# A change to a kernel

A Trainium2 kernel in Tile for eight cores. Each change is traced through the code before it is run; then its result is given, and at the end why.

## The inputs

From the reference program:

~~~python
kernel_name = 'mk_vit_tower_d1_tok_img1024_r4_73d1cf'
~~~

The reference program's inputs, by name, type and shape, before any split over the cores:

~~~text
x: bfloat16 [16, 3, 256, 256]
L0_tok_scharr: bfloat16 [2, 1, 3, 3]
L0_attn_w_qkv: bfloat16 [3072, 256]
L0_attn_w_out: bfloat16 [256, 1024]
L0_ffn_sim_matrix: bfloat16 [256, 16]
L0_ffn_gates: bfloat16 [16]
L0_ffn_q_proj: bfloat16 [16, 256, 128]
L0_ffn_k_proj: bfloat16 [16, 256, 128]
L0_ffn_v_proj: bfloat16 [16, 256, 128]
L0_ffn_o_proj: bfloat16 [16, 128, 256]
~~~

## The kernel

This version passes the check below.

~~~python
import math
import ml_dtypes
import numpy as np
import concourse.bass as bass
import concourse.tile as tile
from concourse import mybir
BF = mybir.dt.bfloat16
F32 = mybir.dt.float32
F32R = mybir.dt.float32r
A = mybir.AluOpType
AF = mybir.ActivationFunctionType
AX = mybir.AxisListType.X
PSUM = bass.MemoryType.PSUM
NI = 2
GRAY = (0.2989, 0.587, 0.114)
def input_shard_spec():
    return {"x": (("core_a", "core_b", "hbm"), None, None, None)}
def _tables():
    p = np.arange(128)
    j = p % 32
    inv = 1.0 / 10000.0 ** (2.0 * j / 64.0)
    ang = (np.arange(256, dtype=np.float32)[None, :] * inv[:, None].astype(np.float32)).astype(np.float32)
    cos, sin = np.cos(ang), np.sin(ang)
    rope = np.concatenate([cos, -sin, sin], axis=1).astype(np.float32)
    mask = np.zeros((128, 320), np.float32)
    c1 = np.arange(128)[None, :] - p[:, None]
    c0 = np.arange(192)[None, :] - p[:, None]
    mask[:, 0:128] = (c1 >= 0) & (c1 <= 64)
    mask[:, 128:320] = (c0 >= 0) & (c0 <= 64)
    diag = np.zeros((128, 3, 130), np.float32)
    for dy in range(3):
        diag[p, dy, p + 2 - dy] = 1.0
    return rope, mask, diag.reshape(128, 390)
def kernel(tc, ins, outs):
    nc = tc.nc
    out = outs[0]
    x_d, sch_d = ins["x"], ins["L0_tok_scharr"]
    wqkv_d, wout_d = ins["L0_attn_w_qkv"], ins["L0_attn_w_out"]
    sim_d, gates_d = ins["L0_ffn_sim_matrix"], ins["L0_ffn_gates"]
    rope_np, mask_np, diag_np = _tables()
    bf = ml_dtypes.bfloat16
    rope_t = nc.inline_tensor(rope_np.astype(bf), name="rope_tab")
    mask_t = nc.inline_tensor(mask_np.astype(bf), name="mask_tab")
    diag_t = nc.inline_tensor(np.concatenate([diag_np, np.eye(128)], axis=1).astype(bf), name="diag_tab")
    with (
        tc.tile_pool(name="const", bufs=1) as cp,
        tc.tile_pool(name="work", bufs=2) as wp,
        tc.tile_pool(name="small", bufs=4) as sp,
        tc.tile_pool(name="ps_s", bufs=1, space=PSUM) as pS,
        tc.tile_pool(name="ps_a", bufs=2, space=PSUM) as pA,
        tc.tile_pool(name="ps_b", bufs=2, space=PSUM) as pB,
        tc.tile_pool(name="ps_f", bufs=2, space=PSUM) as pF,
    ):
        ectx = tc.tile_pool(name="early", bufs=1)
        ep = ectx.__enter__()
        xin = [ep.tile([128, 2, 3, 256], BF, name=f"x{i}") for i in range(NI)]
        def loadx(i, r, eng):
            eng.dma_start(out=xin[i][:, r, :, :], in_=x_d[i, :, r * 128:(r + 1) * 128, :].rearrange("c p w -> p c w"))
        sch = cp.tile([128, 18], BF, name="sch")
        diag = cp.tile([128, 518], BF, name="diag")
        warm = cp.tile([128, 512], BF, name="warm")
        nc.gpsimd.memset(warm[:], 0.0)
        wj = cp.tile([128, 1], F32, name="wj")
        nc.scalar.activation(out=wj[:], in_=warm[:, 0:1], func=AF.Exp)
        wps = pF.tile([128, 512], F32, name="mm")
        for _ in range(15):
            nc.tensor.matmul(wps[:], lhsT=warm[:, 0:128], rhs=warm[:], start=True, stop=True)
        nc.sync.dma_start(out=diag[:], in_=diag_t[:, :])
        nc.sync.dma_start(out=sch[:], in_=sch_d[:, :, :, :].rearrange("o i a b -> (o i a b)").partition_broadcast(128))
        loadx(0, 0, nc.sync)
        loadx(0, 1, nc.sync)
        sim = cp.tile([128, 2, 16], BF, name="sim")
        nc.sync.dma_start(out=sim[:], in_=sim_d[:, :].rearrange("(p a) e -> p a e", a=2))
        gts = cp.tile([128, 16], BF, name="gts")
        nc.sync.dma_start(out=gts[:], in_=gates_d[:].partition_broadcast(128))
        idb = diag[:, 390:518]
        wnat = ep.tile([128, 24, 256], BF, name="wnat")
        for q in range(3):
            nc.sync.dma_start(out=wnat[:, q * 8:(q + 1) * 8, :], in_=wqkv_d[q * 1024:(q + 1) * 1024, :].rearrange("(b p) c -> p b c", p=128))
        rope = cp.tile([128, 3, 256], BF, name="rope")
        nc.sync.dma_start(out=rope[:].rearrange("p a b -> p (a b)"), in_=rope_t[:, :])
        mask = cp.tile([128, 320], BF, name="mask")
        nc.sync.dma_start(out=mask[:], in_=mask_t[:, :])
        for r in range(2):
            loadx(1, r, nc.sync)
        wonat = ep.tile([128, 2, 1024], BF, name="wonat")
        nc.sync.dma_start(out=wonat[:], in_=wout_d[:, :].rearrange("(b p) c -> p b c", p=128))
        mw = []
        for nm in ("q", "k", "v"):
            t = cp.tile([128, 16, 2, 128], BF, name=f"mw{nm}")
            nc.sync.dma_start(out=t[:].rearrange("p e a h -> p e (a h)"), in_=ins[f"L0_ffn_{nm}_proj"][:, :, :].rearrange("e (p a) h -> p e (a h)", a=2))
            mw.append(t)
        ow = cp.tile([128, 16, 256], BF, name="ow")
        nc.sync.dma_start(out=ow[:], in_=ins["L0_ffn_o_proj"][:, :, :].rearrange("e h c -> h e c"))
        mh = cp.tile([128, 16], F32, name="mh")
        nc.gpsimd.memset(mh[:], -0.5)
        zbs = []
        for o in range(2):
            zb = ep.tile([128, 3, 384], F32R, name=f"zb{o}")
            nc.gpsimd.memset(zb[:, :, 0:127].bitcast(F32), 0.0)
            nc.gpsimd.memset(zb[:, :, 257:384].bitcast(F32), 0.0)
            zbs.append(zb)
        grays = []
        for i in range(NI):
            g = ep.tile([128, 2, 258], F32R, name=f"gray{i}")
            nc.gpsimd.memset(g[:, :, 0:1].bitcast(F32), 0.0)
            nc.gpsimd.memset(g[:, :, 257:258].bitcast(F32), 0.0)
            grays.append(g)
        pt = []
        for b in range(4):
            t = cp.tile([128, 2, 384], BF, name=f"pt{b}")
            nc.gpsimd.memset(t[:, :, 320:384], 0.0)
            pt.append(t)
        vt = []
        for i in range(NI):
            t = cp.tile([128, 2, 16, 65], BF, name=f"vt{i}")
            nc.gpsimd.memset(t[:, :, :, 64:65], 1.0)
            vt.append(t)
        onesf = cp.tile([128, 128], F32, name="onesf")
        nc.gpsimd.memset(onesf[:], 1.0)
        idf = cp.tile([128, 128], F32, name="idf")
        nc.gpsimd.tensor_copy(idf[:], idb)
        s18 = cp.tile([128, 18], F32, name="s18")
        nc.vector.tensor_scalar(out=s18[:], in0=sch[:], scalar1=0.5, scalar2=None, op0=A.mult)
        def bands(o):
            for dx in range(3):
                k = o * 3 + dx
                sc = [s18[:, o * 9 + dy * 3 + dx:o * 9 + dy * 3 + dx + 1] for dy in range(3)]
                t1 = sp.tile([128, 130], F32, name="bt1")
                nc.scalar.activation(out=t1[:], in_=diag[:, 0:130], func=AF.Copy, scale=sc[0])
                t2 = sp.tile([128, 130], F32, name="bt2")
                nc.vector.scalar_tensor_tensor(out=t2[:], in0=diag[:, 130:260], scalar=sc[1], in1=t1[:], op0=A.mult, op1=A.add)
                nc.vector.scalar_tensor_tensor(out=zbs[o][:, dx, 127:257], in0=diag[:, 260:390], scalar=sc[2], in1=t2[:], op0=A.mult, op1=A.add)
        snr = cp.tile([128, 2, 16], F32R, name="snr")
        sig = cp.tile([128, 16], F32, name="sig")
        def router_consts():
            simq = sp.tile([128, 2, 16], F32, name="simq")
            nc.vector.tensor_tensor(out=simq[:], in0=sim[:], in1=sim[:], op=A.mult)
            cs = pF.tile([128, 16], F32, name="mm")
            for cc in range(2):
                nc.tensor.matmul(cs[:], lhsT=onesf[:], rhs=simq[:, cc, :], start=cc == 0, stop=cc == 1)
            csx = sp.tile([128, 16], F32, name="csx")
            nc.vector.tensor_scalar(out=csx[:], in0=cs[:], scalar1=1e-24, scalar2=None, op0=A.max)
            csr = sp.tile([128, 16], F32, name="csr")
            nc.gpsimd.tensor_tensor(out=csr[:], in0=csx[:], in1=mh[:], op=A.pow)
            nc.vector.tensor_tensor(out=snr[:], in0=sim[:], in1=csr[:].unsqueeze(1).to_broadcast([128, 2, 16]), op=A.mult)
            sg = sp.tile([128, 16], F32, name="sg")
            nc.scalar.activation(out=sg[:], in_=gts[:], func=AF.Exp, scale=-1.0)
            sg1 = sp.tile([128, 16], F32, name="sg1")
            nc.vector.tensor_scalar(out=sg1[:], in0=sg[:], scalar1=1.0, scalar2=None, op0=A.add)
            nc.vector.reciprocal(out=sig[:], in_=sg1[:])
        def gray(i):
            xi, g = xin[i], grays[i]
            g0 = ep.tile([128, 2, 256], F32, name="g0", bufs=2)
            nc.scalar.mul(g0[:], xi[:, :, 0, :], GRAY[0])
            g1 = ep.tile([128, 2, 256], F32, name="g1", bufs=2)
            nc.vector.scalar_tensor_tensor(out=g1[:], in0=xi[:, :, 1, :], scalar=GRAY[1], in1=g0[:], op0=A.mult, op1=A.add)
            nc.vector.scalar_tensor_tensor(out=g[:, :, 1:257], in0=xi[:, :, 2, :], scalar=GRAY[2], in1=g1[:], op0=A.mult, op1=A.add)
        def conv(i, pool):
            g = grays[i]
            ab = ep.tile([128, 2, 2, 256], F32, name="ab", bufs=2)
            for o in range(2):
                e = pool.tile([128, 2, 256], F32, name="mm")
                for dx in range(3):
                    nc.tensor.matmul(e[:, :, :], lhsT=zbs[o][:, dx, 128:256], rhs=g[:, :, dx:dx + 256], start=dx == 0, stop=False)
                for dx in range(3):
                    nc.tensor.matmul(e[:, 0, :], lhsT=zbs[o][:, dx, 0:128], rhs=g[:, 1, dx:dx + 256], start=False, stop=False)
                    nc.tensor.matmul(e[:, 1, :], lhsT=zbs[o][:, dx, 256:384], rhs=g[:, 0, dx:dx + 256], start=False, stop=dx == 2)
                nc.scalar.activation(out=ab[:, o, :, :], in_=e[:, :, :], func=AF.Abs)
            h = cp.tile([128, 2, 256], F32, name=f"h{i}")
            nc.vector.tensor_tensor(out=h[:], in0=ab[:, 0], in1=ab[:, 1], op=A.add)
            return h
        def stats(h, r, mv):
            st = sp.tile([128, 6], F32, name="st")
            nc.vector.bn_stats(out=st[:], in_=h[:, r, :])
            nc.vector.bn_aggr(out=mv[:, r, :], in_=st[:])
        def ln1(i, h, pool):
            mv = sp.tile([128, 2, 2], F32, name="mv")
            for r in range(2):
                stats(h, r, mv)
            vv = sp.tile([128, 2], F32, name="vv")
            nc.vector.tensor_scalar(out=vv[:], in0=mv[:, :, 1], scalar1=1.0 + 1e-6, scalar2=1e-11, op0=A.mult, op1=A.add)
            rs = sp.tile([128, 2], F32, name="rs")
            nc.gpsimd.tensor_tensor(out=rs[:], in0=vv[:], in1=mh[:, 0:2], op=A.pow)
            xn = wp.tile([128, 2, 256], BF, name="xn")
            for r in range(2):
                nc.vector.tensor_scalar(out=xn[:, r, :], in0=h[:, r, :], scalar1=mv[:, r, 0:1], scalar2=rs[:, r:r + 1], op0=A.subtract, op1=A.mult)
            tp = pool.tile([128, 2, 256], BF, name="mm")
            for r in range(2):
                for cc in range(2):
                    nc.tensor.transpose(tp[:, cc, r * 128:(r + 1) * 128], xn[:, r, cc * 128:(cc + 1) * 128], idb)
            xT = cp.tile([128, 2, 256], BF, name=f"xT{i}")
            nc.vector.tensor_copy(xT[:], tp[:])
            return xT
        wT = cp.tile([128, 2, 3072], BF, name="wT")
        woT = cp.tile([128, 8, 256], BF, name="woT")
        def evac(k, dst, src):
            if k % 2 == 0:
                nc.vector.tensor_copy(dst, src)
            else:
                nc.scalar.copy(dst, src)
        def wtrans(q):
            for cc in range(2):
                tp = pF.tile([128, 8, 128], BF, name="mm")
                for b in range(8):
                    nc.tensor.transpose(tp[:, b, :], wnat[:, q * 8 + b, cc * 128:(cc + 1) * 128], idb)
                if q == 2:
                    for u in range(2):
                        evac(cc, wT[:, cc, q * 1024 + u * 512:q * 1024 + (u + 1) * 512], tp[:, u * 4:(u + 1) * 4, :].rearrange("p a b -> p (a b)"))
                else:
                    for hf in range(2):
                        evac(cc, wT[:, cc, q * 1024:(q + 1) * 1024].rearrange("p (g h j d) -> p h g j d", h=2, j=4, g=4)[:, hf],
                             tp[:].rearrange("p (g b) (j h d) -> p h g (b j) d", j=2, h=2, g=4)[:, hf])
        def wotrans():
            for u in range(2):
                tp = pF.tile([128, 4, 256], BF, name="mm")
                for b in range(4):
                    for cc in range(2):
                        nc.tensor.transpose(tp[:, b, cc * 128:(cc + 1) * 128], wonat[:, cc, (u * 4 + b) * 128:(u * 4 + b + 1) * 128], idb)
                for v in range(2):
                    evac(u, woT[:, u * 4 + v * 2:u * 4 + v * 2 + 2, :], tp[:, v * 2:v * 2 + 2, :])
        def vproj(i, xT, pool):
            V = vt[i]
            for kb in range(2):
                for u in range(2):
                    vp = pool.tile([128, 512], F32, name="mm")
                    for cc in range(2):
                        nc.tensor.matmul(vp[:], lhsT=xT[:, cc, kb * 128:(kb + 1) * 128], rhs=wT[:, cc, 2048 + u * 512:2048 + (u + 1) * 512], start=cc == 0, stop=cc == 1)
                    nc.scalar.copy(V[:, kb, u * 8:(u + 1) * 8, 0:64], vp[:].rearrange("p (a b) -> p a b", a=8))
        hs, xTs = [None] * NI, [None] * NI
        bands(0)
        gray(0)
        bands(1)
        hs[0] = conv(0, pA)
        router_consts()
        wtrans(0)
        wtrans(1)
        xTs[0] = ln1(0, hs[0], pB)
        wtrans(2)
        npt = [0]
        def proj_qk(i, g):
            xT = xTs[i]
            raw = wp.tile([128, 2, 2, 256], BF, name="raw")
            for w in range(2):
                qp = pA.tile([128, 2, 256], F32, name="mm")
                for hf in range(2):
                    for cc in range(2):
                        lh = wT[:, cc, w * 1024 + g * 256 + hf * 128:w * 1024 + g * 256 + hf * 128 + 128]
                        nc.tensor.matmul(qp[:, hf, :], lhsT=lh, rhs=xT[:, cc, :], start=cc == 0, stop=cc == 1)
                nc.scalar.copy(raw[:, w], qp[:])
            t1 = wp.tile([128, 2, 2, 256], BF, name="rt1")
            nc.vector.tensor_tensor(out=t1[:].rearrange("p w h t -> p (w h) t"), in0=raw[:].rearrange("p w h t -> p (w h) t"), in1=rope[:, 0:1, :].to_broadcast([128, 4, 256]), op=A.mult)
            t2 = wp.tile([128, 2, 2, 256], BF, name="rt2")
            nc.vector.tensor_tensor(out=t2[:], in0=raw[:, :, ::-1, :], in1=rope[:, 1:3, :].unsqueeze(1).to_broadcast([128, 2, 2, 256]), op=A.mult)
            qk = wp.tile([128, 2, 2, 256], BF, name="qk")
            nc.vector.tensor_tensor(out=qk[:], in0=t1[:], in1=t2[:], op=A.add)
            return qk
        def att(i, g, qk):
            V, aT = vt[i], aTs[i]
            aos = []
            for u in range(2):
                S = pS.tile([128, 2, 512], F32, name="S")
                for blk in range(2):
                    for hf in range(2):
                        for jj in range(2):
                            j = 2 * u + jj
                            pr = slice(32 * j, 32 * j + 32)
                            if blk == 0:
                                nc.tensor.matmul(S[:, jj, 128:320], lhsT=qk[pr, 1, hf, 0:128], rhs=qk[pr, 0, hf, 0:192], start=hf == 0, stop=hf == 1)
                            else:
                                nc.tensor.matmul(S[:, jj, 0:128], lhsT=qk[pr, 1, hf, 128:256], rhs=qk[pr, 0, hf, 128:256], start=hf == 0, stop=hf == 1)
                P = pt[npt[0] % 4]
                npt[0] += 1
                nc.scalar.activation(out=P[:, :, 0:320], in_=S[:, :, 0:320], func=AF.Exp, scale=0.125)
                nc.vector.tensor_tensor(out=P[:, :, 0:320], in0=P[:, :, 0:320], in1=mask[:].unsqueeze(1).to_broadcast([128, 2, 320]), op=A.mult)
                pv = pB.tile([128, 2, 2, 65], F32, name="mm")
                for jj in range(2):
                    hd = g * 4 + u * 2 + jj
                    nc.tensor.matmul(pv[:, 0, jj, :], lhsT=P[:, jj, 128:256], rhs=V[:, 0, hd, :], start=True, stop=True)
                    nc.tensor.matmul(pv[:, 1, jj, :], lhsT=P[:, jj, 256:384], rhs=V[:, 0, hd, :], start=True, stop=False)
                    nc.tensor.matmul(pv[:, 1, jj, :], lhsT=P[:, jj, 0:128], rhs=V[:, 1, hd, :], start=False, stop=True)
                rd = sp.tile([128, 2, 2], F32, name="rd")
                nc.vector.reciprocal(out=rd[:], in_=pv[:, :, :, 64])
                ao = wp.tile([128, 2, 2, 64], BF, name="ao", bufs=4)
                nc.vector.tensor_tensor(out=ao[:], in0=pv[:, :, :, 0:64], in1=rd[:].unsqueeze(3).to_broadcast([128, 2, 2, 64]), op=A.mult)
                aos.append(ao)
            tp = pB.tile([128, 2, 256], BF, name="mm")
            for u in range(2):
                for qb in range(2):
                    nc.tensor.transpose(tp[:, u, qb * 128:(qb + 1) * 128], aos[u][:, qb].rearrange("p a b -> p (a b)"), idb)
            nc.scalar.copy(aT[:, g * 2:g * 2 + 2, :], tp[:])
        def oproj(i, aT, pool):
            h1 = cp.tile([128, 2, 256], F32, name=f"h1{i}")
            for qb in range(2):
                op_ = pool.tile([128, 256], F32, name="mm")
                for b in range(8):
                    nc.tensor.matmul(op_[:], lhsT=aT[:, b, qb * 128:(qb + 1) * 128], rhs=woT[:, b, :], start=b == 0, stop=b == 7)
                nc.vector.tensor_tensor(out=h1[:, qb, :], in0=op_[:], in1=hs[i][:, qb, :], op=A.add)
            return h1
        aTs = [wp.tile([128, 8, 256], BF, name="aT") for _ in range(NI)]
        qk = {}
        qk[0, 0] = proj_qk(0, 0)
        vproj(0, xTs[0], pB)
        qk[0, 1] = proj_qk(0, 1)
        att(0, 0, qk[0, 0])
        qk[0, 2] = proj_qk(0, 2)
        att(0, 1, qk[0, 1])
        gray(1)
        hs[1] = conv(1, pF)
        qk[0, 3] = proj_qk(0, 3)
        att(0, 2, qk[0, 2])
        wotrans()
        xTs[1] = ln1(1, hs[1], pF)
        ectx.__exit__(None, None, None)
        lctx = tc.tile_pool(name="late", bufs=2, reuse_waits="tile")
        lp_ = lctx.__enter__()
        fin = cp.tile([128, NI * 2, 256], BF, name="fin")
        def router(i, h1, T):
            mv = sp.tile([128, 2, 2], F32, name="mv")
            for r in range(2):
                stats(h1, r, mv)
            ve = sp.tile([128, 2], F32, name="ve")
            nc.vector.tensor_scalar(out=ve[:], in0=mv[:, :, 1], scalar1=1e-5, scalar2=None, op0=A.add)
            r2 = sp.tile([128, 2], F32, name="r2")
            nc.gpsimd.tensor_tensor(out=r2[:], in0=ve[:], in1=mh[:, 0:2], op=A.pow)
            xl = wp.tile([128, 2, 256], F32, name="xl")
            for r in range(2):
                nc.vector.tensor_scalar(out=xl[:, r, :], in0=h1[:, r, :], scalar1=mv[:, r, 0:1], scalar2=r2[:, r:r + 1], op0=A.subtract, op1=A.mult)
            n2 = sp.tile([128, 2], F32, name="n2")
            nc.vector.tensor_tensor(out=n2[:], in0=r2[:], in1=r2[:], op=A.mult)
            n3 = sp.tile([128, 2], F32, name="n3")
            nc.vector.scalar_tensor_tensor(out=n3[:], in0=mv[:, :, 1], scalar=256.0, in1=n2[:], op0=A.mult, op1=A.mult)
            n4 = sp.tile([128, 2], F32, name="n4")
            nc.vector.tensor_scalar(out=n4[:], in0=n3[:], scalar1=1e-24, scalar2=None, op0=A.max)
            iv = sp.tile([128, 2], F32, name="iv")
            nc.gpsimd.tensor_tensor(out=iv[:], in0=n4[:], in1=mh[:, 0:2], op=A.pow)
            tp = T("t").tile([128, 2, 256], F32, name="mm")
            for r in range(2):
                for cc in range(2):
                    nc.tensor.transpose(tp[:, cc, r * 128:(r + 1) * 128], xl[:, r, :].rearrange("p (c a) -> p c a", a=2)[:, :, cc], idf[:])
            xr = wp.tile([128, 2, 256], F32R, name="xr")
            nc.vector.tensor_copy(xr[:], tp[:])
            xb = wp.tile([128, 2, 256], BF, name="xb")
            nc.scalar.copy(xb[:], tp[:])
            lp = T("t").tile([128, 2, 16], F32, name="mm")
            for r in range(2):
                for cc in range(2):
                    nc.tensor.matmul(lp[:, r, :], lhsT=xr[:, cc, r * 128:(r + 1) * 128], rhs=snr[:, cc, :], start=cc == 0, stop=cc == 1)
            lg = sp.tile([128, 2, 16], F32, name="lg")
            t8 = sp.tile([128, 2, 8], F32, name="t8")
            for r in range(2):
                nc.vector.scalar_tensor_tensor(out=lg[:, r, :], in0=lp[:, r, :], scalar=iv[:, r:r + 1], in1=sig[:], op0=A.mult, op1=A.subtract)
                nc.vector.max(out=t8[:, r, :], in_=lg[:, r, :])
            gm = sp.tile([128, 2], F32, name="gm")
            nc.vector.tensor_scalar(out=gm[:], in0=t8[:, :, 0], scalar1=0.0, scalar2=None, op0=A.max)
            ina = sp.tile([128, 2], F32, name="ina")
            nc.vector.tensor_scalar(out=ina[:], in0=t8[:, :, 0], scalar1=0.0, scalar2=None, op0=A.is_le)
            df = sp.tile([128, 2, 16], F32, name="df")
            for r in range(2):
                nc.vector.tensor_scalar(out=df[:, r, :], in0=lg[:, r, :], scalar1=0.0, scalar2=gm[:, r:r + 1], op0=A.max, op1=A.subtract)
            ex = sp.tile([128, 2, 16], F32, name="ex")
            nc.scalar.activation(out=ex[:], in_=df[:], func=AF.Exp)
            fb = sp.tile([128, 2, 16], F32, name="fb")
            for r in range(2):
                nc.vector.tensor_scalar(out=fb[:, r, :], in0=lg[:, r, :], scalar1=t8[:, r, 1:2], scalar2=ina[:, r:r + 1], op0=A.is_ge, op1=A.mult)
            mk = sp.tile([128, 2, 16], F32, name="mk")
            nc.vector.scalar_tensor_tensor(out=mk[:], in0=lg[:], scalar=0.0, in1=fb[:], op0=A.is_gt, op1=A.max)
            em = sp.tile([128, 2, 16], F32, name="em")
            nc.vector.tensor_tensor(out=em[:], in0=ex[:], in1=mk[:], op=A.mult)
            se = sp.tile([128, 2], F32, name="se")
            nc.vector.tensor_reduce(out=se[:], in_=em[:], axis=AX, op=A.add)
            ri = sp.tile([128, 2], F32, name="ri")
            nc.vector.reciprocal(out=ri[:], in_=se[:])
            wb = sp.tile([128, 2, 16], BF, name="wb")
            nc.vector.tensor_tensor(out=wb[:], in0=em[:], in1=ri[:].unsqueeze(2).to_broadcast([128, 2, 16]), op=A.mult)
            return xb, wb
        def moe(i, h1, xb, wb, T, send):
            WB = lp_.tile([128, 16, 256], BF, name="WB")
            zs = [lp_.tile([128, 8, 2, 256], BF, name="zz", bufs=4) for _ in range(2)]
            accs = {}
            def proj(w, e):
                if w not in accs:
                    accs[w] = T(f"acc{w}").tile([128, 256], F32, name="mm")
                for cc in range(2):
                    nc.tensor.matmul(accs[w][:], lhsT=mw[w][:, e, cc, :], rhs=zs[e // 8][:, e % 8, cc, :], start=e == 0 and cc == 0, stop=e == 15 and cc == 1)
            qkT = [None] * 3
            def pevac(w):
                qkT[w] = wp.tile([128, 256], F32R if w < 2 else BF, name=f"qk{w}")
                nc.scalar.copy(qkT[w][:], accs[w][:])
            both = T("two")
            for e2 in range(8):
                bp = T("bp").tile([128, 2, 256], F32, name="mm")
                for ee in range(2):
                    for r in range(2):
                        e = e2 * 2 + ee
                        nc.tensor.matmul(bp[:, ee, r * 128:(r + 1) * 128], lhsT=wb[:, r, e:e + 1].to_broadcast([128, 128]), rhs=idb, start=True, stop=True)
                nc.scalar.copy(WB[:, e2 * 2:e2 * 2 + 2, :], bp[:])
                for ee in range(2):
                    e = e2 * 2 + ee
                    nc.vector.tensor_tensor(out=zs[e // 8][:, e % 8], in0=xb[:], in1=WB[:, e:e + 1, :].to_broadcast([128, 2, 256]), op=A.mult)
                    if both:
                        proj(0, e)
                        proj(1, e)
            yield
            for w in range(3):
                if w == 2 or not both:
                    for e in range(16):
                        proj(w, e)
                pevac(w)
            yield
            sc = 1.0 / math.sqrt(128.0)
            Ss, Ps, rss, PTs, oTs = [], [], [], [], []
            for r in range(2):
                S = T("t").tile([128, 256], F32, name="mm")
                nc.tensor.matmul(S[:], lhsT=qkT[0][:, r * 128:(r + 1) * 128], rhs=qkT[1][:], start=True, stop=True)
                Ss.append(S)
            for r in range(2):
                mx = sp.tile([128, 1], F32, name="mx")
                nc.vector.tensor_reduce(out=mx[:], in_=Ss[r][:], axis=AX, op=A.max)
                nb = sp.tile([128, 1], F32, name="nb")
                nc.vector.tensor_scalar(out=nb[:], in0=mx[:], scalar1=-sc, scalar2=None, op0=A.mult)
                P = wp.tile([128, 256], BF, name="P")
                su = sp.tile([128, 1], F32, name="su")
                nc.scalar.activation(out=P[:], in_=Ss[r][:], func=AF.Exp, scale=sc, bias=nb[:], accum_out=su[:])
                rs = sp.tile([128, 1], F32, name="rsu")
                nc.vector.reciprocal(out=rs[:], in_=su[:])
                Ps.append(P)
                rss.append(rs)
            tv = T("t").tile([128, 2, 128], BF, name="mm")
            for kb in range(2):
                nc.tensor.transpose(tv[:, kb, :], qkT[2][:, kb * 128:(kb + 1) * 128], idb)
            vv = wp.tile([128, 2, 128], BF, name="vv2")
            nc.vector.tensor_copy(vv[:], tv[:])
            for r in range(2):
                tp2 = T("t").tile([128, 2, 128], BF, name="mm")
                for kb in range(2):
                    nc.tensor.transpose(tp2[:, kb, :], Ps[r][:, kb * 128:(kb + 1) * 128], idb)
                PT = wp.tile([128, 2, 128], BF, name="PT")
                nc.vector.tensor_copy(PT[:], tp2[:])
                op2 = T("t").tile([128, 128], F32, name="mm")
                for kb in range(2):
                    nc.tensor.matmul(op2[:], lhsT=vv[:, kb, :], rhs=PT[:, kb, :], start=kb == 0, stop=kb == 1)
                oT = wp.tile([128, 128], BF, name="oT")
                nc.vector.tensor_copy(oT[:], op2[:])
                oTs.append(oT)
            yield
            oe = lp_.tile([128, 16, 256], BF, name="oe", tag="zz", bufs=4)
            for r in range(2):
                rc = slice(r * 128, (r + 1) * 128)
                for u in range(4):
                    nc.vector.tensor_tensor(out=oe[:, u * 4:u * 4 + 4, rc], in0=WB[:, u * 4:u * 4 + 4, rc], in1=oTs[r][:].unsqueeze(1).to_broadcast([128, 4, 128]), op=A.mult)
                f = T("f").tile([128, 256], F32, name="mm")
                for e in range(16):
                    nc.tensor.matmul(f[:], lhsT=oe[:, e, rc], rhs=ow[:, e, :], start=e == 0, stop=e == 15)
                nc.vector.scalar_tensor_tensor(out=fin[:, i * 2 + r, :], in0=f[:], scalar=rss[r][:], in1=h1[:, r, :], op0=A.mult, op1=A.add)
                send(i, r)
        class Banks:
            def __init__(self, table):
                self.table, self.n = table, {}
            def __call__(self, key):
                seq = self.table.get(key, self.table["t"])
                if not isinstance(seq, list):
                    return seq
                self.n[key] = self.n.get(key, -1) + 1
                return seq[self.n[key] % len(seq)]
        T0 = Banks({"t": [pF], "two": False})
        T1 = Banks({"t": [pA, pB], "acc0": [pA], "acc1": [pA], "acc2": [pB], "bp": [pB], "two": True})
        every = [cp.tile([128, 8, 2 * 256], BF, name="ev0"), cp.tile([128, 8, 256], BF, name="ev1"), cp.tile([128, 8, 256], BF, name="ev2")]
        ov = out[:, :, :].rearrange("(s i) (t p) c -> i p s t c", i=NI, p=128)
        with tc.collective(replica_groups=[list(range(8))], shared_outs=[e[:] for e in every], sems=3) as cc_:
            def send(i, r):
                if i == 0 and r == 0:
                    return
                k = 0 if i == 0 else 1 + r
                src = fin[:, 0:2, :].rearrange("p a c -> p (a c)") if i == 0 else fin[:, 2 + r, :]
                n = cc_.remote_dma_broadcast_einops(every[k][:], src, remote_sem=cc_.sems[k], repeat="R p f -> S p R f")
                cc_.wait_inc(cc_.sems[k], n, acquire=[every[k][:]])
                if i == 0:
                    for t in range(2):
                        nc.sync.dma_start(out=ov[0][:, :, t, :], in_=every[0][:, :, t * 256:(t + 1) * 256])
                else:
                    nc.sync.dma_start(out=ov[1][:, :, r, :], in_=every[k][:])
            att(0, 3, qk[0, 3])
            h10 = oproj(0, aTs[0], pB)
            xb0, wb0 = router(0, h10, T0)
            qk[1, 0] = proj_qk(1, 0)
            vproj(1, xTs[1], pB)
            qk[1, 1] = proj_qk(1, 1)
            att(1, 0, qk[1, 0])
            m0 = moe(0, h10, xb0, wb0, T0, send)
            next(m0)
            qk[1, 2] = proj_qk(1, 2)
            att(1, 1, qk[1, 1])
            qk[1, 3] = proj_qk(1, 3)
            att(1, 2, qk[1, 2])
            att(1, 3, qk[1, 3])
            h11 = oproj(1, aTs[1], pB)
            xb1, wb1 = router(1, h11, T1)
            m1 = moe(1, h11, xb1, wb1, T1, send)
            next(m1)
            next(m0)
            next(m0)
            next(m1)
            next(m1)
            list(m0)
            list(m1)
        lctx.__exit__(None, None, None)
~~~

## The check

Each version is built for the chip and then run in the instruction-level simulator with its race detector on. The run must end, and the outputs must be finite and agree with the reference within bounds. A version can fail by a data race, a semaphore race, a deadlock, NaN or inf, wrong values, a read of memory that it has not written, or a refusal by the build. The simulator fills memory that was never written with NaN and refuses most reads of bytes that still belong to an earlier tile. Tile gives a tile its slot at its first write; tiles of one tag take their slots in the order in which the code first writes them, while other ready work may be reordered; a deadlock over slots is found when the kernel is built. The race detector takes semaphore waits and drains, with what follows from them, as order. Queue order serves between TensorE's matmuls and transposes, except in the row-tile case below; on another engine it does not order a compute instruction's write after an earlier compute instruction's read, whatever the distance. It also counts as data races, when nothing orders them, two engines on one PSUM bank and 32-partition quadrant, reads included; two matmuls from different row tiles of one tiling mode into one bank and quadrant; and two Pool instructions in which different Q7 cores both read or both write the same 16 partitions, the cores being counted from each operand's start partition. A wait on an engine's compute instruction covers its earlier compute instructions. Most reads of SBUF or PSUM bytes last written under another tensor's name are refused, padding included.

## Change 1, to the kernel above

~~~diff
--- before.py
+++ after.py
@@ -126,9 +126,9 @@
             for dx in range(3):
                 k = o * 3 + dx
                 sc = [s18[:, o * 9 + dy * 3 + dx:o * 9 + dy * 3 + dx + 1] for dy in range(3)]
-                t1 = sp.tile([128, 130], F32, name="bt1")
+                t1 = ep.tile([128, 130], F32, name="bt1", bufs=3)
                 nc.scalar.activation(out=t1[:], in_=diag[:, 0:130], func=AF.Copy, scale=sc[0])
-                t2 = sp.tile([128, 130], F32, name="bt2")
+                t2 = ep.tile([128, 130], F32, name="bt2", bufs=3)
                 nc.vector.scalar_tensor_tensor(out=t2[:], in0=diag[:, 130:260], scalar=sc[1], in1=t1[:], op0=A.mult, op1=A.add)
                 nc.vector.scalar_tensor_tensor(out=zbs[o][:, dx, 127:257], in0=diag[:, 260:390], scalar=sc[2], in1=t2[:], op0=A.mult, op1=A.add)
         snr = cp.tile([128, 2, 16], F32R, name="snr")
@@ -252,7 +252,7 @@
             nc.vector.tensor_tensor(out=t1[:].rearrange("p w h t -> p (w h) t"), in0=raw[:].rearrange("p w h t -> p (w h) t"), in1=rope[:, 0:1, :].to_broadcast([128, 4, 256]), op=A.mult)
             t2 = wp.tile([128, 2, 2, 256], BF, name="rt2")
             nc.vector.tensor_tensor(out=t2[:], in0=raw[:, :, ::-1, :], in1=rope[:, 1:3, :].unsqueeze(1).to_broadcast([128, 2, 2, 256]), op=A.mult)
-            qk = wp.tile([128, 2, 2, 256], BF, name="qk")
+            qk = wp.tile([128, 2, 2, 256], BF, name="qk", bufs=3)
             nc.vector.tensor_tensor(out=qk[:], in0=t1[:], in1=t2[:], op=A.add)
             return qk
         def att(i, g, qk):
@@ -302,15 +302,18 @@
         qk[0, 0] = proj_qk(0, 0)
         vproj(0, xTs[0], pB)
         qk[0, 1] = proj_qk(0, 1)
+        gray(1)
+        hs[1] = conv(1, pF)
         att(0, 0, qk[0, 0])
+        xTs[1] = ln1(1, hs[1], pF)
         qk[0, 2] = proj_qk(0, 2)
         att(0, 1, qk[0, 1])
-        gray(1)
-        hs[1] = conv(1, pF)
         qk[0, 3] = proj_qk(0, 3)
         att(0, 2, qk[0, 2])
+        qk[1, 0] = proj_qk(1, 0)
+        att(0, 3, qk[0, 3])
+        vproj(1, xTs[1], pF)
         wotrans()
-        xTs[1] = ln1(1, hs[1], pF)
         ectx.__exit__(None, None, None)
         lctx = tc.tile_pool(name="late", bufs=2, reuse_waits="tile")
         lp_ = lctx.__enter__()
@@ -480,23 +483,20 @@
                         nc.sync.dma_start(out=ov[0][:, :, t, :], in_=every[0][:, :, t * 256:(t + 1) * 256])
                 else:
                     nc.sync.dma_start(out=ov[1][:, :, r, :], in_=every[k][:])
-            att(0, 3, qk[0, 3])
+            qk[1, 1] = proj_qk(1, 1)
             h10 = oproj(0, aTs[0], pB)
+            att(1, 0, qk[1, 0])
             xb0, wb0 = router(0, h10, T0)
-            qk[1, 0] = proj_qk(1, 0)
-            vproj(1, xTs[1], pB)
-            qk[1, 1] = proj_qk(1, 1)
-            att(1, 0, qk[1, 0])
-            m0 = moe(0, h10, xb0, wb0, T0, send)
-            next(m0)
             qk[1, 2] = proj_qk(1, 2)
             att(1, 1, qk[1, 1])
             qk[1, 3] = proj_qk(1, 3)
             att(1, 2, qk[1, 2])
             att(1, 3, qk[1, 3])
             h11 = oproj(1, aTs[1], pB)
+            m0 = moe(0, h10, xb0, wb0, T0, send)
             xb1, wb1 = router(1, h11, T1)
             m1 = moe(1, h11, xb1, wb1, T1, send)
+            next(m0)
             next(m1)
             next(m0)
             next(m0)
~~~

### Trace

1. Hunks in order:
 - `bt1`, `bt2` move from pool `small` (4 slots) to `early`, `bufs=3`.
 - Tag `qk` in `work` goes from 2 slots to 3.
 - `gray(1)`, `conv(1, pF)` and `ln1(1, ..., pF)` move forward around `att(0,0)`; `proj_qk(1,0)`, `att(0,3)` and `vproj(1, ..., pF)` move ahead of `wotrans()` and the early pool's exit.
 - In the collective, `proj_qk(1,1)` precedes `oproj(0)`, `att(1,0)` precedes `router(0)`, and `moe(0)` with its first `next(m0)` moves after `oproj(1)`, the `next` after `router(1)` and the creation of `m1`.

2. Does the SBUF still fit? Bytes per partition, padded to 32:
 - `const`: 98112 (mw 24576, every 16384, wT 12288, vt 8320, ow 8192, pt 6144, the rest 22208).
 - `work`: 49664, of which `qk` is 3×2048.
 - `small`: without bt, 1888×4 = 7552.
 - `early`: x 6144, wnat 12288, wonat 4096, zb 9216, gray 4160, g0 4096, g1 4096, ab 8192, bt 6×544 = 3264; sum 55552.
 - Total 210880. The Trainium skill gives about 208 KiB usable, so about 1,900 remain. The net growth is 2048 + 3264 − 4352 = 960. `late` needs 2×8192 + 4×8192 = 49152, below the 55552 that `early` vacates. It fits.

3. Do six `bt1` tiles deadlock on three slots? `bands(0)` takes 0, 1, 2; `bands(1)` takes 0, 1, 2 again. Each `t1` is last read by the Vector line that writes `t2`, and each `t2` by the line that writes `zbs[o][:, dx, 127:257]`. Neither consumer needs a later tile, so a slot always frees. Both are fully written, 130 columns, before reading. Their bytes may later belong to `WB` or `zz`; those are written whole before being read, and `early` exits after all bt accesses have been traced, like those of `g0` and `ab`.

4. Is any `qk` slot overwritten while live? Write order: 00, 01, 02, 03, 10, 11, 12, 13, slots 0,1,2,0,1,2,0,1. Tile 03 takes the slot of 00, whose `att(0,0)` precedes it; 10 takes 01's after `att(0,1)`; 11 takes 02's after `att(0,2)`; 12 takes 03's after `att(0,3)`; 13 takes 10's after `att(1,0)`. Every release is earlier in code, so no cycle.

5. Are moved values defined in time? `hs[1]` is set before `att(0,0)`, and `xTs[1]` directly after it, before `proj_qk(1,0)`. `vt[1]` is filled by `vproj(1)` before `att(1,0)`; its ones column comes from the memset. `woT` is written by `wotrans()` before `oproj(0)`, and `aTs[0]` is complete after `att(0,3)`. The two `aT` tiles have two slots. `xin`, `zbs`, `grays` and `wonat` are all read before the exit. All reads have writers.

6. Do PSUM slots form a cycle? Banks: pS 2, pA 2, pB 2, pF 2, total 8. pF now sees conv's two `e` tiles (Abs frees each), ln1's `tp`, four `vp`, two wotrans `tp`, the router(0) tiles, then m0's `bp`. Each is evacuated by its own next instruction. `att` in pB takes pv, pv, tp; the third needs only the first pv's `ao`. `oproj(0)` releases both `op_` tiles through its add. `vp` is [128,512] F32, one bank. No holder waits on a later tile.

7. Does S suffer across row tiles? `pr = slice(32*j, ...)` with j = 2u+jj puts one row tile in each bank per u; the next u reuses S only after the Exp has read it. The P rotation keeps its sequence 0,1,2,3, as att order per image is unchanged. The order between different att calls is data tracked.

8. Does the moved generator starve? `wb0`, `xb0` and `h10` live across `router(1)`: `xb` has two slots, `wb` four, h10 is const. The `zz` order is m0's two, m1's two, then oe of m0. That oe needs m0's first z, last read by the proj in the second `next(m0)`, earlier in code. m1 holds both pA slots for acc0 and acc1 and takes `bp` from pB, while m0 uses pF only. `pevac` frees pA before m1's later tiles need it. The banks of `T1` are drawn in the former order, since `T0` has its own counter.

9. Sends: `list(m0)` still precedes `list(m1)`, and the semaphore lines are untouched, so the remote writes keep their order and destinations.

10. Forecast: no fault found. The riskiest new access is late-pool reuse over the bt bytes together with the close space total; step 3's ordering and step 2's about 1,900 spare bytes close them. A pass is expected.

Verdict before the run: it passes the check (chance of passing: 87 in 100).

### Result

The version passed the check.

## Why change 1 passed

A near version deadlocked:

~~~text
concourse.bass_interp.DeadlockException: Deadlock detected!
Tile oT_1634 (needed by I-1635, InstTensorCopy from kernel.py::447) is waiting for a slot of tag 'oT' (without tag= or offset=, a tile's tag is its name) of pool 'work' (bufs=2); all of that tag's slots are held by oT_1587, oT_1597.
If the tiles on a line above must be live at the same time, raise bufs= for their tag or give some of them another tag.
Core 0, ins I-1645, InstTensorCopy from kernel.py::447 deadlocked waiting for instruction I-1635, InstTensorCopy from kernel.py::447 to start in instruction I-1645
[cut]
~~~

From that version to this one:

~~~diff
--- before.py
+++ after.py
@@ -500,4 +500,5 @@
             next(m1)
             next(m0)
+            next(m0)
             next(m1)
             next(m1)
~~~

The easiest break is tag `oT`: two slots in pool `work`, while both images' pairs stay live until the final stage. Three `next(m0)` now run before the third `next(m1)`, so image 0's pair is written first. Image 1's pair must wait for slots, but image 0's `oe` multiplies, in `list(m0)`, need from image 1 only that its two `zz` tiles of the first `next(m1)` are written first, and those need no `oT`. They can run ahead and free the slots; their `f` comes from pF, which `T1` never uses. The `zz` order agrees: `oe` of image 0, then of image 1.

The near version lacks one `next(m0)`. Image 1's third stage then takes both slots, as `oT_1587` and `oT_1597`, and image 0's first, `oT_1634`, is third in code order and comes only in `list(m0)`. Image 1's pair is released by its own `oe`, which by the slot rule may not be written before image 0's `oe` of the same tag `zz`; that one needs `oT_1634`. The cycle is found at the build. The rule is the settled one that tiles of one tag are first written in code order; the message gives the slot side, the code the `zz` side.

On a chip. No chip run of this version is shown, and a pass in the simulator leaves that open.

The trace in hindsight. The forecast was right. The deciding place was step 8, which set out the `zz` order and the split of pF from pA and pB, but it never examined tag `oT`, whose two slots serve four tiles; the pass there rests on an unmade check. The sums in step 2 recount to 98112, 49664, 7552 and 55552, total 210880, and the slot rotation in step 4 holds. Step 6's "No holder waits on a later tile" is too wide: image 1's `op2`, in pA, is held until its copy gets an `oT` slot, which image 0's `oe` multiplies, later in the code, must free; no cycle follows, as those multiplies need no slot of pA or pB. Two wordings are inexact without harm: in step 3, `WB`, image 1's two `zz` tiles of the first `next(m1)` and the `oe` tiles are not written whole before being read but slice by slice, each slice before its own read; in step 6, the `tp` and `lp` tiles of `router` and the `tp` tiles of `wotrans()` are each read out by two instructions, not one. The result settles the doubts on space, the `qk` rotation, the earlier pF tiles and the bt reuse.

To carry over. When generator stages that share slot tags are moved or interleaved, write out the first-write order of every tag whose tiles live across a yield, and check that two such tags (here `oT` and `zz`) take the images in the same order.
